# A change to a kernel

A Trainium2 kernel in Tile for eight cores. Each change is traced through the code before it is run; then its result is given, and at the end why.

## The inputs

From the reference program:

~~~python
kernel_name = 'mk_adaln_d1_jaxref_r2_3463e7'
~~~

The reference program's inputs, by name, type and shape, before any split over the cores:

~~~text
L0_attn_x: bfloat16 [4, 2048, 512]
L0_attn_Wq: bfloat16 [512, 512]
L0_attn_bq: bfloat16 [512]
L0_attn_Wk: bfloat16 [512, 512]
L0_attn_bk: bfloat16 [512]
L0_attn_Wv: bfloat16 [512, 512]
L0_attn_bv: bfloat16 [512]
L0_attn_Wo: bfloat16 [512, 512]
L0_attn_bo: bfloat16 [512]
L0_ffn_Wg: bfloat16 [512, 16]
L0_ffn_bg: bfloat16 [16]
L0_ffn_W1: bfloat16 [16, 512, 2048]
L0_ffn_b1: bfloat16 [16, 2048]
L0_ffn_W2: bfloat16 [16, 2048, 512]
L0_ffn_b2: bfloat16 [16, 512]
L0_c: bfloat16 [4, 512]
L0_wmod: bfloat16 [512, 3072]
~~~

## The kernel

This version passes the check below.

~~~python
import concourse.bass as bass
from concourse import mybir
from concourse.bass import IndirectOffsetOnAxis
BF = mybir.dt.bfloat16
F32 = mybir.dt.float32
I32 = mybir.dt.int32
I16 = mybir.dt.int16
U32 = mybir.dt.uint32
ALU = mybir.AluOpType
ACTF = mybir.ActivationFunctionType
AX = mybir.AxisListType
GROUPS = [list(range(8))]
ROW = 259
SCALE = 1.0 / 32 ** 0.5
EPS = 1e-5
ALL = ("core_a", "core_b", "hbm")
def input_shard_spec():
    return {
        "L0_wmod": (None, ALL),
        "L0_attn_Wq": (None, "hbm"),
        "L0_attn_Wk": (None, ("core_a", "core_b")),
        "L0_attn_Wv": (None, "hbm"),
        "L0_attn_Wo": (("core_a", "core_b"), None),
        "L0_ffn_W1": (ALL, None, None),
        "L0_ffn_b1": (ALL, None),
        "L0_ffn_W2": (ALL, None, None),
        "L0_ffn_b2": (ALL, None),
    }
def kernel(tc, ins, outs):
    nc = tc.nc
    V, S, G, T, SY = nc.vector, nc.scalar, nc.gpsimd, nc.tensor, nc.sync
    x4 = ins["L0_attn_x"]
    xflat = x4.rearrange("b l d -> (b l) d")
    out = outs[0].rearrange("b l d -> (b l) d")
    pid = nc.partition_id()
    xg = nc.dram_tensor("xg", [8192, ROW], I32)
    def after(later, earlier, why):
        tc.add_manual_dep(
            later.ins, earlier.ins.name,
            mybir.DependencyInfo(mybir.DependencyClass.Sync, mybir.DependencyReason.DATA), reason=why)
    with (
        tc.sbuf_pool(name="const", bufs=1) as cp,
        tc.sbuf_pool(name="wts", bufs=1) as wp,
        tc.psum_pool(name="ps", bufs=1) as ps,
    ):
        att = tc.sbuf_pool(name="att", bufs=2)
        kp = att.__enter__()
        S.preload_act_table_set("natural_log_exp_and_others")
        def early(shape, dt, name):
            return kp.tile(shape, dt, name=name, bufs=1)
        def tp_ps(shape, dt=BF):
            return ps.tile(shape, dt, name="tp", tag="tp", bufs=2)
        def mm_ps(shape, dt=F32):
            return ps.tile(shape, dt, name="mm", tag="mm", bufs=3)
        def sm_ps(shape, dt=F32):
            return ps.tile(shape, dt, name="sm", tag="sm", bufs=2)
        def load(eng, shape, name, src, dt=BF, pool=None):
            t = early(shape, dt, name) if pool is None else pool.tile(shape, dt, name=name)
            eng.dma_start(out=t[:], in_=src)
            return t
        def cols_of(name):
            return ins[name].rearrange("(t p) d -> p t d", p=128)
        c_sb = load(SY, [4, 512], "c_sb", ins["L0_c"][:, :])
        Wkq = load(S, [128, 4, 128], "Wkq", cols_of("L0_attn_Wk"))
        Wqh = load(S, [128, 4, 256], "Wqh", cols_of("L0_attn_Wq"))
        vr = early([40, 128], BF, "vr")
        SY.dma_start(out=vr[32:36, :], in_=ins["L0_attn_bq"].rearrange("(t p) -> t p", p=128))
        SY.dma_start(out=vr[36:40, :], in_=ins["L0_attn_bv"].rearrange("(t p) -> t p", p=128))
        SY.dma_start(out=vr[0:32, :], in_=ins["L0_ffn_b1"].rearrange("e (t p) -> (e t) p", p=128))
        wm = load(S, [128, 4, 384], "wm", cols_of("L0_wmod"))
        xt = early([128, 8, 512], BF, "xt")
        xv = xflat.rearrange("(j k p) d -> p j k d", k=8, p=128)
        def load_x(lo, hi, dep=None):
            d = SY.dma_start(out=xt[:, lo:hi, :], in_=xv[:, lo:hi, bass.ds(pid, 1), :])
            if dep is not None:
                after(d, dep, "later segments come behind the modulation")
        Woo = load(SY, [128, 512], "Woo", ins["L0_attn_Wo"][:, :])
        load_x(0, 2)
        Wvh = load(SY, [128, 4, 256], "Wvh", cols_of("L0_attn_Wv"))
        S_sb = load(SY, [64, 512], "S_sb", x4.rearrange("b (n s) d -> (b n) s d", s=128)[:, 0, :])
        bo1 = early([1, 512], BF, "bo1")
        Wg = cp.tile([128, 4, 16], BF, name="Wg")
        bg4 = early([4, 16], BF, "bg4")
        b2r = cp.tile([1, 2, 512], BF, name="b2r")
        def late_loads(dep):
            load_x(4, 8, dep)
            SY.dma_start(out=bo1[:], in_=ins["L0_attn_bo"].rearrange("(o d) -> o d", o=1))
            SY.dma_start(out=Wg[:], in_=ins["L0_ffn_Wg"].rearrange("(t p) e -> p t e", p=128))
            SY.dma_start(out=bg4[:], in_=ins["L0_ffn_bg"].rearrange("(o d) -> o d", o=1).to_broadcast([4, 16]))
            SY.dma_start(out=b2r[:], in_=ins["L0_ffn_b2"].rearrange("(o e) d -> o e d", o=1))
        W1s = [wp.tile([128, 4, 2048], BF, name="W1_%d" % e, bufs=1) for e in range(2)]
        W2s = [wp.tile([128, 16, 512], BF, name="W2_%d" % e, bufs=1) for e in range(2)]
        def load_w1(e, dep):
            for t in range(4):
                d = SY.dma_start(out=W1s[e][:, t, :], in_=ins["L0_ffn_W1"][e, t * 128:(t + 1) * 128, :])
                after(d, dep, "weights come behind the attention's loads")
        def load_w2(e, dep):
            for t in range(4):
                d = SY.dma_start(
                    out=W2s[e][:, t * 4:(t + 1) * 4, :],
                    in_=ins["L0_ffn_W2"][e, t * 512:(t + 1) * 512, :].rearrange("(t p) d -> p t d", p=128))
                after(d, dep, "weights come behind the attention's loads")
        def band(t, pat, lo, width, cm):
            G.affine_select(out=t, in_=t, pattern=pat, compare_op=ALU.is_ge, fill=0.0, base=lo, channel_multiplier=cm)
            G.affine_select(out=t, in_=t, pattern=[[-st, n] for st, n in pat], compare_op=ALU.is_ge, fill=0.0,
                            base=width - 1 - lo, channel_multiplier=-cm)
        ident = cp.tile([128, 128], BF, name="ident")
        with tc.high_priority():
            for one in (ident,):
                G.memset(one[:], 1.0)
                G.affine_select(out=one[:], in_=one[:], pattern=[[-1, 128]], compare_op=ALU.is_equal,
                                fill=0.0, base=0, channel_multiplier=1)
        warm = cp.tile([128, 512], BF, name="warm")
        V.memset(warm[:], 0.0)
        wps = ps.tile([128, 512], F32, name="warmps", tag="ix", bufs=1)
        for i in range(6):
            T.matmul(wps[:], lhsT=warm[:, 0:128], rhs=warm[:], start=True, stop=True)
        triu = cp.tile([128, 128], BF, name="triu")
        G.memset(triu[:], 1.0)
        G.affine_select(out=triu[:], in_=triu[:], pattern=[[1, 128]], compare_op=ALU.is_gt,
                        fill=0.0, base=0, channel_multiplier=-1)
        triun = cp.tile([128, 128], BF, name="triun")
        G.tensor_scalar(triun[:], triu[:], -1.0, None, op0=ALU.mult)
        nones = cp.tile([128, 128], BF, name="nones")
        G.memset(nones[:], -1.0)
        iorep = cp.tile([128, 2, 32, 16], I16, name="iorep")
        ones = cp.tile([128, 128], BF, name="ones")
        G.memset(ones[:], 1.0)
        epsb = cp.tile([128, 1], F32, name="epsb")
        G.memset(epsb[:], EPS)
        zer = cp.tile([128, 64], F32, name="zer")
        G.memset(zer[:], 0.0)
        iota_i = cp.tile([128, 128], I32, name="iota_i")
        G.iota(iota_i[:], pattern=[[1, 128]], base=0, channel_multiplier=0)
        selT = cp.tile([4, 4, 128], BF, name="selT")
        G.tensor_copy(selT[:], ident[0:4, 0:4].unsqueeze(2).to_broadcast([4, 4, 128]))
        bsel = cp.tile([4, 64], BF, name="bsel")
        G.memset(bsel[:], 1.0)
        band(bsel[:], [[1, 64]], 0, 16, -16)
        moff = cp.tile([4, 64], BF, name="moff")
        G.tensor_scalar(moff[:], bsel[:], -1.0, 1e30, op0=ALU.add, op1=ALU.mult)
        pid2 = cp.tile([128, 2], I32, name="pid2")
        V.tensor_copy(pid2[:], iota_i[:, bass.ds(pid * 2, 2)])
        own = cp.tile([64, 8, 1], BF, name="own")
        V.tensor_copy(own[:], ident[0:64, 0:64].rearrange("p (j k) -> p j k", k=8)[:, :, bass.ds(pid, 1)])
        selh = cp.tile([64, 8, 128], BF, name="selh")
        prow_i = cp.tile([128, 1], I32, name="prow_i")
        G.iota(prow_i[:], pattern=[[0, 1]], base=1, channel_multiplier=1)
        prow = cp.tile([128, 1], F32, name="prow")
        G.tensor_copy(prow[:], prow_i[:])
        G.tensor_copy(iorep[:, 0], iota_i[:, 0:32].unsqueeze(2).to_broadcast([128, 32, 16]))
        G.tensor_scalar(iorep[:, 1], iorep[:, 0], 32.0, None, op0=ALU.mult)
        blkf = cp.tile([128, 64], BF, name="blkf")
        G.tensor_copy(blkf[:], iota_i[:, 0:64])
        shift = cp.tile([32, 4, 128], BF, name="shift")
        G.memset(shift[:], 1.0)
        G.affine_select(out=shift[:], in_=shift[:], pattern=[[-32, 4], [1, 128]], compare_op=ALU.is_equal,
                        fill=0.0, base=0, channel_multiplier=-1)
        ET = mybir.EngineType
        order = tc.manual_schedule(engines={ET.PE, ET.DVE, ET.Activation, ET.Pool})
        order.__enter__()
        def rstd_of(dst, var, n, P=128):
            lnv = kp.tile([P, n], F32, name="lnv%d" % n, bufs=4)
            S.activation(lnv[:], var, ACTF.Ln, bias=epsb[0:P, :])
            S.activation(dst, lnv[:], ACTF.Exp, scale=-0.5)
        Mb = early([128, 8, 257], BF, "Mb")
        Nb = early([128, 8, 257], BF, "Nb")
        Mloc = early([128, 257], BF, "Mloc")
        Nloc = early([128, 257], BF, "Nloc")
        mod = early([128, 8, 12], F32, "mod")
        mymod = early([128, 3, 4], F32, "mymod")
        cc0 = tc.collective(replica_groups=GROUPS, shared_outs=[mod[:], Mb[:], Nb[:]], sems=3)
        cc = cc0.__enter__()
        modv = mod[:].rearrange("p r (k b) -> p (r k) b", b=4)
        nv = Nb[:].rearrange("p (c h) f -> p c h f", h=2)
        def ncols(it):
            return nv[:, :, it // 2, (it % 2) * 128:(it % 2) * 128 + 128]
        def mcol(i):
            return modv[:, 4 * i:4 * i + 4, :]
        cps0 = sm_ps([128, 4, 4], BF)
        for t in range(4):
            T.transpose(cps0[:, t, :], c_sb[:, t * 128:(t + 1) * 128], ident[0:4, 0:4])
        es = early([128, 4, 4], F32, "es")
        S.activation(es[:], cps0[:], ACTF.Exp, scale=-1.0)
        V.tensor_scalar(es[:], es[:], 1.0, None, op0=ALU.add)
        V.reciprocal(es[:], es[:])
        sT = early([128, 4, 4], F32, "sT")
        V.tensor_tensor(sT[:], es[:], cps0[:], op=ALU.mult)
        s2 = early([128, 4, 2, 4], BF, "s2")
        V.tensor_copy(s2[:, :, 0, :], sT[:])
        V.tensor_tensor(s2[:, :, 1, :], sT[:], s2[:, :, 0, :], op=ALU.subtract)
        vps = tp_ps([128, 40])
        T.transpose(vps[:], vr[:], ident[0:40, 0:40])
        vcol = cp.tile([128, 40], F32, name="vcol")
        S.copy(vcol[:], vps[:])
        b8 = cp.tile([128, 8], BF, name="b8")
        V.tensor_copy(b8[:], vcol[:, 32:40])
        def keep_warm(n):
            for _ in range(n):
                T.matmul(wps[:], lhsT=warm[:, 0:128], rhs=warm[:], start=True, stop=True)
        def product(dst, left, right, bias, loc, sem):
            p = mm_ps([128, 257])
            for it in range(2):
                for et in range(4):
                    T.matmul(p[:, it * 128:(it + 1) * 128], lhsT=left[:, et, it * 128:(it + 1) * 128], rhs=right[:, et, :],
                             start=et == 0, stop=et == 3)
            for et in range(4):
                T.matmul(p[:, 256:257], lhsT=right[:, et, :], rhs=b8[:, bias + et:bias + et + 1], start=et == 0, stop=et == 3)
            S.copy(loc[:], p[:])
            return cc.remote_dma_broadcast_einops(dst[:], loc[:], remote_sem=sem, repeat="R p f -> S p R f")
        inc_m = product(Mb, Wqh, Wkq, 0, Mloc, cc.sems[1])
        mps = sm_ps([128, 3, 2, 4])
        for k in range(3):
            for t in range(4):
                T.matmul(mps[:, k, :, :].rearrange("p s b -> p (s b)"), lhsT=wm[:, t, k * 128:(k + 1) * 128],
                         rhs=s2[:, t, :, :].rearrange("p s b -> p (s b)"), start=t == 0, stop=t == 3)
        load_x(2, 4, V.tensor_reduce(mymod[:], mps[:].rearrange("p k s b -> p k b s"), axis=AX.X, op=ALU.add))
        inc_mod = cc.remote_dma_broadcast_einops(
            mod[:], mymod[:].rearrange("p k b -> p (k b)"), remote_sem=cc.sems[0], repeat="R p f -> S p R f")
        wop = tp_ps([128, 4, 128])
        for et in range(4):
            T.transpose(wop[:, et, :], Woo[:, et * 128:(et + 1) * 128], ident[:])
        WoTo = early([128, 4, 128], BF, "WoTo")
        mvs = early([128, 8, 2], F32, "mvs")
        rs1 = early([128, 8], F32, "rs1")
        xhs = {}
        hT = early([128, 4, 8, 128], BF, "hT")
        def ln1_stats(j):
            st = kp.tile([128, 6], F32, name="st", bufs=4)
            V.bn_stats(st[:], xt[:, j, :])
            V.bn_aggr(mvs[:, j, :], st[:])
        def ln1_xh(j, eng):
            xhs[j] = kp.tile([128, 512], BF, name="xh", bufs=6)
            eng.tensor_scalar(xhs[j][:], xt[:, j, :], mvs[:, j, 0:1], rs1[:, j:j + 1], op0=ALU.subtract, op1=ALU.mult)
        def ln1_t(j):
            p = tp_ps([128, 4, 128])
            for t in range(4):
                T.transpose(p[:, t, :], xhs[j][:, t * 128:(t + 1) * 128], ident[:])
            return p
        def ln1_part(j, eng, p, ts):
            b = j // 2
            for t in ts:
                sc, bi = ca1[:, t, b:b + 1], modv[:, t, b:b + 1]
                if eng is S:
                    S.activation(hT[:, t, j, :], p[:, t, :], ACTF.Identity, bias=bi, scale=sc)
                else:
                    V.tensor_scalar(hT[:, t, j, :], p[:, t, :], sc, bi, op0=ALU.mult, op1=ALU.add)
        ca1 = cp.tile([128, 4, 4], F32, name="ca1")
        cb1 = cp.tile([128, 4, 4], F32, name="cb1")
        cbT = cp.tile([128, 4, 4], BF, name="cbT")
        sbT = cp.tile([128, 4, 4], BF, name="sbT")
        gT = cp.tile([128, 2, 4, 4], BF, name="gT")
        gab = early([4, 512], BF, "gab")
        def pair_rstd(j):
            rstd_of(rs1[:, j:j + 2], mvs[:, j:j + 2, 1], 2)
        V.tensor_copy(WoTo[:], wop[:])
        ln1_stats(0)
        ln1_stats(1)
        inc_n = product(Nb, Wvh, WoTo, 4, Nloc, cc.sems[2])
        pair_rstd(0)
        stS = kp.tile([64, 6], F32, name="stS")
        V.bn_stats(stS[:], S_sb[:])
        mvS = kp.tile([64, 2], F32, name="mvS")
        V.bn_aggr(mvS[:], stS[:])
        rsS = kp.tile([64, 1], F32, name="rsS")
        rstd_of(rsS[:], mvS[:, 1:2], 1, 64)
        ln1_xh(0, V)
        ln1_xh(1, V)
        V.tensor_scalar(S_sb[:], S_sb[:], mvS[:, 0:1], rsS[:], op0=ALU.subtract, op1=ALU.mult)
        t0, t1 = ln1_t(0), ln1_t(1)
        G.tensor_copy(selh[:], own[:].to_broadcast([64, 8, 128]))
        pS = sm_ps([128, 4, 64], BF)
        for t in range(4):
            T.transpose(pS[:, t, :], S_sb[:, t * 128:(t + 1) * 128], ident[0:64, 0:64])
        cc.wait_inc(cc.sems[0], inc_mod, acquire=[mod[:]])
        V.tensor_scalar(ca1[:], mcol(1), 1.0, None, op0=ALU.add)
        ln1_part(0, V, t0, range(4))
        ln1_part(1, S, t1, range(4))
        keep_warm(4)
        cc.wait_inc(cc.sems[1], inc_m, acquire=[Mb[:]])
        kb = cp.tile([128, 4], F32, name="kb")
        got_m = V.tensor_scalar(kb[:], Mb[:].rearrange("p (c h) f -> p c h f", h=2)[:, :, 0, 256], SCALE, None, op0=ALU.mult)
        late_loads(got_m)
        load_w1(0, got_m)
        load_w2(0, got_m)
        load_w1(1, got_m)
        hST = early([128, 4, 64], BF, "hST")
        hSf = early([128, 4, 4, 16], F32, "hSf")
        V.tensor_tensor(hSf[:], pS[:].rearrange("p t (b n) -> p t b n", b=4),
                        ca1[:].unsqueeze(3).to_broadcast([128, 4, 4, 16]), op=ALU.mult)
        V.tensor_tensor(hST[:].rearrange("p t (b n) -> p t b n", b=4), hSf[:],
                        mcol(0).unsqueeze(3).to_broadcast([128, 4, 4, 16]), op=ALU.add)
        g2 = modv.rearrange("p (w z) b -> p w z b", w=2)[:, :, 8:12, :]
        gm = early([128, 2, 4, 4], F32, "gm")
        gs = early([128, 2, 4, 4], F32, "gs")
        V.scalar_tensor_tensor(gm[:], g2, -1.0, g2, op0=ALU.mult, op1=ALU.max)
        V.tensor_scalar(gs[:], g2, 0.0, -0.5, op0=ALU.is_ge, op1=ALU.add)
        V.tensor_scalar(gm[:], gm[:], 0.25, 2.0, op0=ALU.max, op1=ALU.mult)
        V.tensor_tensor(gT[:], gm[:], gs[:], op=ALU.mult)
        WgB = cp.tile([128, 4, 4, 16], BF, name="WgB")
        G.tensor_scalar(cb1[:], mcol(4), 1.0, None, op0=ALU.add)
        G.tensor_copy(sbT[:], mcol(3))
        G.tensor_copy(cbT[:], cb1[:])
        for b in range(4):
            G.tensor_tensor(WgB[:, b, :, :], Wg[:], cb1[:, :, b:b + 1].to_broadcast([128, 4, 16]), op=ALU.mult)
        qTs = {}
        def mblock(it, jt):
            return Mb[:, 2 * jt + it // 2, (it % 2) * 128:(it % 2) * 128 + 128]
        def q_half(p, b, half, k):
            if half == 0 and k == 0:
                qTs[b] = kp.tile([128, 4, 256], BF, name="qT", bufs=3)
            jt = 2 * half + k
            for it in range(4):
                T.matmul(p[:, k, :], lhsT=mblock(it, jt),
                         rhs=hT[:, it, 2 * b:2 * b + 2, :].rearrange("p a s -> p (a s)"), start=it == 0, stop=it == 3)
        def q_out(p, b, half):
            for k in range(2):
                jt = 2 * half + k
                S.activation(qTs[b][:, jt, :], p[:, k, :], ACTF.Identity, bias=kb[:, jt:jt + 1], scale=SCALE)
        def make_q(b, half):
            p = mm_ps([128, 2, 256])
            q_half(p, b, half, 0)
            q_half(p, b, half, 1)
            q_out(p, b, half)
        def softmax_a(sc, P, n, tag):
            nb = kp.tile([P, 1], F32, name="nb" + tag)
            V.tensor_reduce(nb[:], sc, axis=AX.X, op=ALU.max, negate=True)
            sm = kp.tile([P, 1], F32, name="smm" + tag)
            ex = kp.tile([P, n], F32, name="ex" + tag)
            S.activation(ex[:], sc, ACTF.Exp, bias=nb[:], accum_out=sm[:])
            return ex, sm
        def softmax_b(dst, ex, sm):
            V.reciprocal(sm[:], sm[:])
            V.tensor_scalar(dst, ex[:], sm[:], None, op0=ALU.mult)
        live = [dict() for _ in range(8)]
        def scores(a):
            d = live[a]
            ba, s = divmod(a, 2)
            sc = sm_ps([128, 128])
            for it in range(4):
                T.matmul(sc[:], lhsT=qTs[ba][:, it, s * 128:(s + 1) * 128], rhs=hT[:, it, a, :], start=it == 0, stop=it == 3)
            d["ex"], d["sm"] = softmax_a(sc[:], 128, 128, "a")
        make_q(0, 0)
        make_q(0, 1)
        ln1_stats(2)
        ln1_stats(3)
        pair_rstd(2)
        qsp = sm_ps([128, 4, 64])
        for jt in range(4):
            for it in range(4):
                T.matmul(qsp[:, jt, :], lhsT=mblock(it, jt), rhs=hST[:, it, :], start=it == 0, stop=it == 3)
        qS = early([128, 4, 64], BF, "qS")
        V.scalar_tensor_tensor(qS[:], qsp[:], SCALE, kb[:].unsqueeze(2).to_broadcast([128, 4, 64]), op0=ALU.mult, op1=ALU.add)
        gap = tp_ps([4, 512])
        for t in range(4):
            T.transpose(gap[:, t * 128:(t + 1) * 128], gT[:, 0, t, :], ident[:])
        scores(0)
        ln1_xh(2, V)
        ln1_xh(3, V)
        S.copy(gab[:], gap[:])
        gps = sm_ps([64, 64])
        for it in range(4):
            T.matmul(gps[:], lhsT=qS[:, it, :], rhs=hST[:, it, :], start=it == 0, stop=False)
        T.matmul(gps[:], lhsT=bsel[:], rhs=moff[:], start=False, stop=True)
        ag = early([64, 64], BF, "ag")
        exg, smg = softmax_a(gps[:], 64, 64, "g")
        t2 = ln1_t(2)
        gbcs = []
        def gate_rows(b):
            p = mm_ps([128, 512])
            T.matmul(p[:], lhsT=selT[:, b, :], rhs=gab[:], start=True, stop=True)
            gbc = early([128, 512], BF, "gbc%d" % b)
            if b == 0:
                V.tensor_copy(gbc[:], p[:])
            else:
                S.copy(gbc[:], p[:])
            gbcs.append(gbc)
        cc.wait_inc(cc.sems[2], inc_n, acquire=[Nb[:]])
        cc0.__exit__(None, None, None)
        vsp = mm_ps([64, 512])
        for it in range(4):
            T.matmul(vsp[:], lhsT=hST[:, it, :], rhs=ncols(it), start=it == 0, stop=it == 3)
        softmax_b(ag[:], exg, smg)
        gate_rows(0)
        t3 = ln1_t(3)
        g8 = mm_ps([64, 512])
        T.matmul(g8[:], lhsT=bsel[:], rhs=gab[:], start=True, stop=True)
        ga8 = early([64, 512], BF, "ga8")
        nbp = sm_ps([1, 512], BF)
        for c in range(4):
            T.transpose(nbp[:, c * 128:(c + 1) * 128], Nb[:, 2 * c, 256:257], ident[:])
        rrow = early([1, 512], BF, "rrow")
        V.scalar_tensor_tensor(rrow[:], nbp[:], 2.0, bo1[:], op0=ALU.mult, op1=ALU.add)
        agp = sm_ps([64, 64], BF)
        T.transpose(agp[:], ag[:], ident[0:64, 0:64])
        agT = early([64, 64], BF, "agT")
        V.tensor_copy(agT[:], agp[:])
        vS = early([64, 512], BF, "vS")
        S.copy(vS[:], vsp[:])
        S.copy(ga8[:], g8[:])
        ln1_part(3, S, t3, range(4))
        R = early([64, 512], BF, "R")
        def head_rows():
            rp8 = mm_ps([64, 512])
            T.matmul(rp8[:], lhsT=ones[0:1, 0:64], rhs=rrow[:], start=True, stop=False)
            T.matmul(rp8[:], lhsT=agT[:], rhs=vS[:], start=False, stop=True)
            V.tensor_tensor(R[:], rp8[:], ga8[:], op=ALU.mult)
        def late_stats(e):
            ln1_stats(e)
            rstd_of(rs1[:, e:e + 1], mvs[:, e, 1:2], 1)
        tab = cp.tile([4, 3, 512], BF, name="tab")
        def table_rows():
            for k, src in enumerate((cbT[:], sbT[:], gT[:, 1])):
                p = tp_ps([4, 512])
                for t in range(4):
                    T.transpose(p[:, t * 128:(t + 1) * 128], src[:, t, :], ident[:])
                S.copy(tab[:, k, :], p[:])
        lhi = cp.tile([4, 16], BF, name="lhi")
        llo = cp.tile([4, 16], BF, name="llo")
        def gate_bias():
            lps = sm_ps([4, 16])
            for it in range(4):
                T.matmul(lps[:], lhsT=sbT[:, it, :], rhs=Wg[:, it, :], start=it == 0, stop=it == 3)
            lrow = cp.tile([4, 16], F32, name="lrow")
            V.tensor_tensor(lrow[:], lps[:], bg4[:], op=ALU.add)
            V.tensor_copy(lhi[:], lrow[:])
            V.tensor_tensor(llo[:], lrow[:], lhi[:], op=ALU.subtract)
        ln1_part(2, V, t2, range(4))
        late_stats(4)
        xr = cp.tile([128, 8, ROW], I32, name="xr")
        Ejs = [cp.tile([128, 8], U32, name="E%d" % j) for j in range(8)]
        mk = cp.tile([128, 2, 64], BF, name="mk")
        cum = cp.tile([128, 2, 65], BF, name="cum")
        G.memset(cum[:, 0, 0:1], -4.0)
        G.memset(cum[:, 1, 0:1], 4.0)
        G.memset(cum[0:1, 1, 0:1], 5.0)
        slots = cp.tile([32, 64], F32, name="slots")
        G.memset(slots[:], 0.0)
        metas = [xr[:, j, 256:259].bitcast(F32) for j in range(8)]
        x1s = [xr[:, j, 0:256].bitcast(BF) for j in range(8)]
        def tick(t):
            a, ba = t, t // 2
            d = live[a]
            b = t - 1 if t >= 1 else None
            c = t - 2 if t >= 2 else None
            e = t + 4 if t < 4 else None
            at = kp.tile([128, 128], BF, name="at")
            softmax_b(at[:], d["ex"], d["sm"])
            if e is not None:
                ln1_xh(e, V)
            if c is not None:
                second_t(c)
            if t < 6:
                qp = mm_ps([128, 2, 256])
                q_half(qp, t // 2 + 1, t % 2, 0)
                q_half(qp, t // 2 + 1, t % 2, 1)
            p = tp_ps([128, 128])
            T.transpose(p[:], at[:], ident[:])
            atT = kp.tile([128, 128], BF, name="atT")
            S.copy(atT[:], p[:])
            if t < 6:
                q_out(qp, t // 2 + 1, t % 2)
            if b is not None:
                second_stats(b)
            if t == 7:
                route_pos(2, 2)
            if e is not None:
                te = ln1_t(e)
                ln1_part(e, V, te, (2, 3))
            vp = mm_ps([128, 512])
            for it in range(4):
                T.matmul(vp[:], lhsT=hT[:, it, a, :], rhs=ncols(it), start=it == 0, stop=it == 3)
            if t == 0:
                head_rows()
            if e is not None:
                ln1_part(e, S, te, (0, 1))
            if t < 3:
                late_stats(t + 5)
            if t == 1:
                gate_bias()
            if c is not None:
                logits(c)
            v = kp.tile([128, 512], BF, name="v")
            V.tensor_tensor(v[:], vp[:], gbcs[ba][:], op=ALU.mult)
            if t < 7:
                scores(a + 1)
            if t == 5:
                route_pos(0, 2)
            if t == 6:
                route_slots(0, 2)
            op = mm_ps([128, 512])
            T.matmul(op[:], lhsT=ident[:], rhs=xt[:, a, :], start=True, stop=False)
            T.matmul(op[:], lhsT=selh[:, a, :], rhs=R[:], start=False, stop=False)
            T.matmul(op[:], lhsT=atT[:], rhs=v[:], start=False, stop=True)
            if c is not None:
                choose(c)
            S.copy(x1s[a], op[:])
            if b is not None:
                second_norm(b)
            if c is not None:
                V.reciprocal(metas[c][:, 2:3], live[c]["sm2"][:])
                send_rows(c)
            if t in (1, 3, 5):
                gate_rows((t + 1) // 2)
            if t == 4:
                route_mask(0, 2)
            if t == 5:
                route_keys(0, 2)
                route_first(0, 2)
                route_second(0, 2)
            if t == 6:
                route_mask(2, 2)
            if t == 7:
                route_keys(2, 2)
                route_first(2, 2)
                route_second(2, 2)
            if t >= 5:
                arrive(t - 5)
                bases(1, None)
        def second_t(c):
            xh2T = kp.tile([128, 4, 128], BF, name="xh2T")
            p = tp_ps([128, 4, 128])
            for q in range(4):
                T.transpose(p[:, q, :], live[c]["xh2"][:, q * 128:(q + 1) * 128], ident[:])
            S.copy(xh2T[:], p[:])
            live[c]["xh2T"] = xh2T
        def second_stats(b):
            st = kp.tile([128, 6], F32, name="st", bufs=4)
            V.bn_stats(st[:], x1s[b])
            V.bn_aggr(metas[b][:, 0:2], st[:])
            rstd_of(metas[b][:, 1:2], metas[b][:, 1:2], 1)
        def logits(c):
            lp = sm_ps([128, 16])
            for q in range(4):
                T.matmul(lp[:], lhsT=live[c]["xh2T"][:, q, :], rhs=WgB[:, c // 2, q, :], start=q == 0, stop=False)
            T.matmul(lp[:], lhsT=selT[:, c // 2, :], rhs=lhi[:], start=False, stop=False)
            T.matmul(lp[:], lhsT=selT[:, c // 2, :], rhs=llo[:], start=False, stop=True)
            live[c]["lp"] = lp
        def choose(c):
            lp = live[c]["lp"]
            m8 = kp.tile([128, 8], F32, name="m8")
            i8 = kp.tile([128, 8], U32, name="i8", bufs=3)
            V.max_with_indices(m8[:], i8[:], lp[:])
            nm = kp.tile([128, 1], F32, name="nm")
            V.tensor_scalar(nm[:], m8[:, 0:1], -1.0, None, op0=ALU.mult)
            ex2 = kp.tile([128, 16], F32, name="ex2")
            sm2 = kp.tile([128, 1], F32, name="sm2")
            S.activation(ex2[:], lp[:], ACTF.Exp, bias=nm[:], accum_out=sm2[:])
            live[c]["sm2"] = sm2
            live[c]["inc"] = cc.remote_dma_broadcast_einops(
                Ejs[c][:], i8[:, 0:1], remote_sem=cc.sems[c], repeat="R p f -> S p (R f)")
        def tail():
            second_t(6)
            second_stats(7)
            route_slots(2, 2)
            route_mask(4, 2)
            second_norm(7)
            logits(6)
            route_pos(4, 2)
            choose(6)
            V.reciprocal(metas[6][:, 2:3], live[6]["sm2"][:])
            second_t(7)
            route_keys(4, 2)
            route_first(4, 2)
            logits(7)
            choose(7)
            send_rows(6)
            V.reciprocal(metas[7][:, 2:3], live[7]["sm2"][:])
            send_rows(7)
            table_rows()
            arrive(3)
            bases(1, live[4]["seen"])
            route_second(4, 2)
            route_slots(4, 2)
            route_mask(6, 2)
            route_pos(6, 2)
            route_keys(6, 2)
            route_first(6, 2)
            route_second(6, 2, True)
            for j in range(4, 8):
                arrive(j)
            bases(5, live[6]["seen"])
        def second_norm(b):
            live[b]["xh2"] = kp.tile([128, 512], BF, name="xh2", bufs=3)
            V.tensor_scalar(live[b]["xh2"][:], x1s[b], metas[b][:, 0:1], metas[b][:, 1:2], op0=ALU.subtract, op1=ALU.mult)
        def send_rows(c):
            live[c]["incx"] = cc.remote_dma_broadcast_einops(
                xg[c * 1024:(c + 1) * 1024, :], xr[:, c, :], remote_sem=cc.sems[8 + c], repeat="R p f -> S (R p) f")
        def route_mask(j, n):
            w, bl = 8 * n, slice(8 * j, 8 * (j + n))
            for k in range(n):
                cc.wait_inc(cc.sems[j + k], live[j + k]["inc"], acquire=[Ejs[j + k][:]])
                live[j]["seen"] = V.tensor_tensor(
                    mk[:, :, 8 * (j + k):8 * (j + k + 1)], Ejs[j + k][:].unsqueeze(1).to_broadcast([128, 2, 8]),
                    pid2[:].unsqueeze(2).to_broadcast([128, 2, 8]), op=ALU.is_equal)
            for e in range(2):
                V.tensor_tensor_scan(cum[:, e, 8 * j + 1:8 * j + w + 1], mk[:, e, bl], zer[:, 0:w],
                                     cum[:, e, 8 * j:8 * j + 1], op0=ALU.add, op1=ALU.add)
        def route_pos(j, n):
            w, bl = 8 * n, slice(8 * j, 8 * (j + n))
            rp = ps.tile([128, 2, w], F32, name="rp", tag="ix", bufs=1)
            for e, (tri, one) in enumerate(((triun, nones), (triu, ones))):
                T.matmul(rp[:, e, :], lhsT=tri[:], rhs=mk[:, e, bl], start=True, stop=False)
                T.matmul(rp[:, e, :], lhsT=one[:], rhs=cum[:, e, bl], start=False, stop=True)
            live[j]["pos"] = rp
        def route_keys(j, n):
            w, bl = 8 * n, slice(8 * j, 8 * (j + n))
            ks = kp.tile([128, 2, w], F32, name="ks", bufs=1)
            V.tensor_tensor(ks[:], live[j]["pos"][:], mk[:, :, bl], op=ALU.mult)
            ki = kp.tile([128, w], I16, name="ki", bufs=1)
            V.scalar_tensor_tensor(ki[:], ks[:, 0, :], -1.0, ks[:, 1, :], op0=ALU.add, op1=ALU.add)
            lo = kp.tile([128, w], I16, name="lo", bufs=1)
            V.tensor_scalar(lo[:], ki[:], 31, None, op0=ALU.bitwise_and)
            hi = kp.tile([128, w], I16, name="hi", bufs=1)
            V.tensor_tensor(hi[:], ki[:], lo[:], op=ALU.subtract)
            live[j]["hl"] = hi, lo
        def route_first(j, n):
            w = 8 * n
            hi, lo = live[j]["hl"]
            oh = kp.tile([128, 32, w], BF, name="oh", bufs=1)
            V.tensor_tensor(oh[:], hi[:].unsqueeze(1).to_broadcast([128, 32, w]), iorep[:, 1], op=ALU.is_equal)
            A = kp.tile([128, 32, w], BF, name="A", bufs=1)
            V.tensor_tensor(A[:], lo[:].unsqueeze(1).to_broadcast([128, 32, w]), iorep[:, 0], op=ALU.is_equal)
            live[j]["A"], live[j]["oh"] = A, oh
        def route_second(j, n, aside=False):
            w, bl = 8 * n, slice(8 * j, 8 * (j + n))
            oh = live[j]["oh"]
            Bm = kp.tile([128, 64, w], BF, name="Bm", bufs=1)
            V.tensor_tensor(Bm[:, 32:64, :], oh[:], blkf[:, bl].unsqueeze(1).to_broadcast([128, 32, w]), op=ALU.mult)
            if aside:
                S.activation(Bm[:, 0:32, :], oh[:], ACTF.Copy, scale=prow[:])
            else:
                V.tensor_scalar(Bm[:, 0:32, :], oh[:], prow[:], None, op0=ALU.mult)
            live[j]["B"] = Bm
        def slot_sums(j, n):
            A, Bm = live[j]["A"], live[j]["B"]
            ips = ps.tile([32, 64], F32, name="ips", tag="ix", bufs=1)
            for i in range(8 * n):
                T.matmul(ips[:], lhsT=A[:, :, i], rhs=Bm[:, :, i], start=i == 0, stop=i == 8 * n - 1)
            return ips
        def route_slots(j, n):
            V.tensor_tensor(slots[:], slots[:], slot_sums(j, n)[:], op=ALU.add)
        def arrive(j):
            xgj = xg[j * 1024:(j + 1) * 1024, :]
            cc.wait_inc(cc.sems[8 + j], live[j]["incx"], acquire=[xgj])
        pieces = iter(range(32))
        def bases(n, behind):
            for _, c in zip(range(n), pieces):
                base(c, behind)
        def base(c, behind):
            rows = slice(c * 256, (c + 1) * 256)
            d = SY.dma_start(out=out[rows, :], in_=xg[rows, 0:256].bitcast(BF), cond=(pid == 0))
            if behind is not None:
                after(d, behind, "base rows come behind the exchange")
        with tc.collective(replica_groups=GROUPS, shared_outs=[xg[:, :]] + [e[:] for e in Ejs], sems=16) as cc:
            for t in range(8):
                tick(t)
            tail()
        slb = cp.tile([32, 2, 8, 4], BF, name="slb")
        V.tensor_tensor(slb[:], slots[:].rearrange("p (v q h) -> p v q h", v=2, h=4),
                        slot_sums(6, 2)[:].rearrange("p (v q h) -> p v q h", v=2, h=4), op=ALU.add)
        ip2 = sm_ps([128, 2, 8])
        for h in range(4):
            T.matmul(ip2[:], lhsT=shift[:, h, :], rhs=slb[:, :, :, h], start=h == 0, stop=h == 3)
        ipv = cp.tile([128, 8], F32, name="ipv")
        V.tensor_scalar(ipv[:], ip2[:, 1, :], 128.0, None, op0=ALU.mult)
        idp = cp.tile([128, 8], F32, name="idp")
        V.tensor_tensor(idp[:], ip2[:, 0, :], ipv[:], op=ALU.add)
        bad = cp.tile([128, 8], F32, name="bad")
        V.tensor_scalar(bad[:], idp[:], 0.5, 16384.0, op0=ALU.is_lt, op1=ALU.mult)
        idx = cp.tile([128, 8], I32, name="idx")
        V.scalar_tensor_tensor(idx[:], idp[:], -1.0, bad[:], op0=ALU.add, op1=ALU.add)
        att.__exit__(None, None, None)
        late = tc.sbuf_pool(name="late", bufs=2, reuse_waits="tile")
        kp = late.__enter__()
        wps = ps.tile([128, 512], F32, name="warmps", tag="ix", bufs=1)
        keep_warm(3)
        gts = []
        for q in range(8):
            gt = kp.tile([128, ROW], I32, name="gt%d" % q, bufs=1)
            after(G.memset(gt[:], 0), live[6]["seen"], "gathers' tiles come behind the routing's sends")
            gts.append(gt)
        for q in range(8):
            gath = G.indirect_dma_start(out=gts[q][:], out_offset=None, in_=xg[:, :],
                                        in_offset=IndirectOffsetOnAxis(ap=idx[:, q:q + 1], axis=0),
                                        bounds_check=8191, oob_is_err=False)
            bases(1, gath)
        bases(32, gath)
        load_w2(1, gath)
        bti = cp.tile([128, 8], I32, name="bti")
        V.tensor_scalar(bti[:], idx[:], 11, None, op0=ALU.arith_shift_right)
        ohb = cp.tile([128, 8, 4], BF, name="ohb")
        V.tensor_tensor(ohb[:], bti[:].unsqueeze(2).to_broadcast([128, 8, 4]),
                        iota_i[:, 0:4].unsqueeze(1).to_broadcast([128, 8, 4]), op=ALU.is_equal)
        obp = tp_ps([4, 8, 128])
        for q in range(8):
            T.transpose(obp[:, q, :], ohb[:, q, :], ident[:])
        obT = cp.tile([4, 8, 128], BF, name="obT")
        V.tensor_copy(obT[:], obp[:])
        keep_warm(2)
        idall = kp.tile([128, 8, 8], I32, name="idall", bufs=1)
        yas = [kp.tile([128, 8, 512], BF, name="ya%d" % q, bufs=1) for q in range(8)]
        b2bc = []
        for e in range(2):
            p = sm_ps([128, 512])
            T.matmul(p[:], lhsT=ones[0:1, :], rhs=b2r[:, e, :], start=True, stop=True)
            row = cp.tile([128, 512], BF, name="b2bc%d" % e)
            S.copy(row[:], p[:])
            b2bc.append(row)
        def prep(q, dummies=0):
            meta = gts[q][:, 256:259].bitcast(F32)
            pc = sm_ps([128, 512])
            T.matmul(pc[:], lhsT=obT[:, q, :], rhs=tab[:, 0, :], start=True, stop=True)
            cbt = kp.tile([128, 512], BF, name="cbt")
            S.copy(cbt[:], pc[:])
            pb = sm_ps([128, 512])
            T.matmul(pb[:], lhsT=obT[:, q, :], rhs=tab[:, 1, :], start=True, stop=True)
            sbt = kp.tile([128, 512], BF, name="sbt")
            S.copy(sbt[:], pb[:])
            xq = kp.tile([128, 512], BF, name="xq")
            V.tensor_scalar(xq[:], gts[q][:, 0:256].bitcast(BF), meta[:, 0:1], meta[:, 1:2], op0=ALU.subtract, op1=ALU.mult)
            h1 = kp.tile([128, 512], BF, name="h1")
            V.tensor_tensor(h1[:], xq[:], cbt[:], op=ALU.mult)
            h2 = kp.tile([128, 512], BF, name="h2")
            V.tensor_tensor(h2[:], h1[:], sbt[:], op=ALU.add)
            keep_warm(2 * dummies)
            p = tp_ps([128, 4, 128])
            for t in range(4):
                T.transpose(p[:, t, :], h2[:, t * 128:(t + 1) * 128], ident[:])
            hT = kp.tile([128, 4, 128], BF, name="hT", bufs=3)
            S.copy(hT[:], p[:])
            keep_warm(dummies)
            pg = sm_ps([128, 512])
            T.matmul(pg[:], lhsT=obT[:, q, :], rhs=tab[:, 2, :], start=True, stop=True)
            gbt = kp.tile([128, 512], F32, name="gbt", bufs=2)
            S.activation(gbt[:], pg[:], ACTF.Copy, scale=meta[:, 2:3])
            z = kp.tile([128, 512], F32, name="z", bufs=2)
            V.tensor_tensor(z[:], gbt[:], b2bc[q // 4][:], op=ALU.mult)
            V.tensor_tensor(z[:], z[:], gts[q][:, 0:256].bitcast(BF), op=ALU.add)
            return hT, gbt, z
        with tc.collective(replica_groups=GROUPS, shared_outs=[idall[:]] + [y[:] for y in yas], sems=8) as cc:
            nxt = prep(0, 2)
            order.__exit__(None, None, None)
            for q in range(8):
                e, i = divmod(q, 4)
                hT, gbt, z = nxt
                if q < 7:
                    nxt = prep(q + 1)
                aT = kp.tile([128, 16, 128], BF, name="aT")
                for hg in range(4):
                    p = mm_ps([128, 4, 128])
                    for h in range(4):
                        ht = hg * 4 + h
                        for t in range(4):
                            T.matmul(p[:, h, :], lhsT=W1s[e][:, t, ht * 128:(ht + 1) * 128], rhs=hT[:, t, :], start=t == 0, stop=t == 3)
                    for h in range(4):
                        ht = hg * 4 + h
                        bcol = vcol[:, e * 16 + ht:e * 16 + ht + 1]
                        if h % 2:
                            S.activation(aT[:, ht, :], p[:, h, :], ACTF.Relu, bias=bcol)
                        else:
                            V.tensor_scalar(aT[:, ht, :], p[:, h, :], bcol, 0.0, op0=ALU.add, op1=ALU.max)
                p = mm_ps([128, 512])
                for ht in range(16):
                    T.matmul(p[:], lhsT=aT[:, ht, :], rhs=W2s[e][:, ht, :], start=ht == 0, stop=ht == 15)
                y1 = kp.tile([128, 512], F32, name="y1")
                V.tensor_tensor(y1[:], p[:], gbt[:], op=ALU.mult)
                y2 = kp.tile([128, 512], BF, name="y2")
                V.tensor_tensor(y2[:], y1[:], z[:], op=ALU.add)
                inc = 0
                if q == 0:
                    inc += cc.remote_dma_broadcast_einops(idall[:], idx[:], remote_sem=cc.sems[0], repeat="R p f -> S p R f")
                inc += cc.remote_dma_broadcast_einops(yas[q][:], y2[:], remote_sem=cc.sems[q], repeat="R p f -> S p R f")
                cc.wait_inc(cc.sems[q], inc, acquire=[yas[q][:]] + ([idall[:]] if q == 0 else []))
                for r in range(8):
                    sc_i = G.indirect_dma_start(out=out[:, :], out_offset=IndirectOffsetOnAxis(ap=idall[:, r, q:q + 1], axis=0),
                                                in_=yas[q][:, r, :], in_offset=None, bounds_check=8191, oob_is_err=False)
                    tc.declare_no_dep(sc_i.ins, group="sc", reason="rows of distinct tokens")
                    tc.add_to_no_dep_group("sc", sc_i.ins)
        late.__exit__(None, None, None)
~~~

## The check

Each version is built for the chip and then run in the instruction-level simulator with its race detector on. The run must end, and the outputs must be finite and agree with the reference within bounds. A version can fail by a data race, a semaphore race, a deadlock, NaN or inf, wrong values, a read of memory that it has not written, or a refusal by the build. The simulator fills memory that was never written with NaN and refuses most reads of bytes that still belong to an earlier tile. Tile gives a tile its slot at its first write; tiles of one tag take their slots in the order in which the code first writes them, while other ready work may be reordered; a deadlock over slots is found when the kernel is built.

## Change 1, to the kernel above

~~~diff
--- before.py
+++ after.py
@@ -366,6 +366,9 @@
         exg, smg = softmax_a(gps[:], 64, 64, "g")
         t2 = ln1_t(2)
         gbcs = []
+        def late_stats(e):
+            ln1_stats(e)
+            rstd_of(rs1[:, e:e + 1], mvs[:, e, 1:2], 1)
         def gate_rows(b):
             p = mm_ps([128, 512])
             T.matmul(p[:], lhsT=selT[:, b, :], rhs=gab[:], start=True, stop=True)
@@ -380,34 +383,33 @@
         vsp = mm_ps([64, 512])
         for it in range(4):
             T.matmul(vsp[:], lhsT=hST[:, it, :], rhs=ncols(it), start=it == 0, stop=it == 3)
+        late_stats(4)
         softmax_b(ag[:], exg, smg)
-        gate_rows(0)
-        t3 = ln1_t(3)
-        g8 = mm_ps([64, 512])
-        T.matmul(g8[:], lhsT=bsel[:], rhs=gab[:], start=True, stop=True)
-        ga8 = early([64, 512], BF, "ga8")
+        vS = early([64, 512], BF, "vS")
+        S.copy(vS[:], vsp[:])
         nbp = sm_ps([1, 512], BF)
         for c in range(4):
             T.transpose(nbp[:, c * 128:(c + 1) * 128], Nb[:, 2 * c, 256:257], ident[:])
         rrow = early([1, 512], BF, "rrow")
-        V.scalar_tensor_tensor(rrow[:], nbp[:], 2.0, bo1[:], op0=ALU.mult, op1=ALU.add)
         agp = sm_ps([64, 64], BF)
         T.transpose(agp[:], ag[:], ident[0:64, 0:64])
         agT = early([64, 64], BF, "agT")
         V.tensor_copy(agT[:], agp[:])
-        vS = early([64, 512], BF, "vS")
-        S.copy(vS[:], vsp[:])
+        V.scalar_tensor_tensor(rrow[:], nbp[:], 2.0, bo1[:], op0=ALU.mult, op1=ALU.add)
+        g8 = mm_ps([64, 512])
+        T.matmul(g8[:], lhsT=bsel[:], rhs=gab[:], start=True, stop=True)
+        ga8 = early([64, 512], BF, "ga8")
         S.copy(ga8[:], g8[:])
+        t3 = ln1_t(3)
         ln1_part(3, S, t3, range(4))
+        gate_rows(0)
+        ln1_part(2, V, t2, range(4))
         R = early([64, 512], BF, "R")
         def head_rows():
             rp8 = mm_ps([64, 512])
             T.matmul(rp8[:], lhsT=ones[0:1, 0:64], rhs=rrow[:], start=True, stop=False)
             T.matmul(rp8[:], lhsT=agT[:], rhs=vS[:], start=False, stop=True)
             V.tensor_tensor(R[:], rp8[:], ga8[:], op=ALU.mult)
-        def late_stats(e):
-            ln1_stats(e)
-            rstd_of(rs1[:, e:e + 1], mvs[:, e, 1:2], 1)
         tab = cp.tile([4, 3, 512], BF, name="tab")
         def table_rows():
             for k, src in enumerate((cbT[:], sbT[:], gT[:, 1])):
@@ -425,8 +427,6 @@
             V.tensor_tensor(lrow[:], lps[:], bg4[:], op=ALU.add)
             V.tensor_copy(lhi[:], lrow[:])
             V.tensor_tensor(llo[:], lrow[:], lhi[:], op=ALU.subtract)
-        ln1_part(2, V, t2, range(4))
-        late_stats(4)
         xr = cp.tile([128, 8, ROW], I32, name="xr")
         Ejs = [cp.tile([128, 8], U32, name="E%d" % j) for j in range(8)]
         mk = cp.tile([128, 2, 64], BF, name="mk")
@@ -450,28 +450,43 @@
                 ln1_xh(e, V)
             if c is not None:
                 second_t(c)
-            if t < 6:
+            vp = mm_ps([128, 512])
+            def values():
+                for it in range(4):
+                    T.matmul(vp[:], lhsT=hT[:, it, a, :], rhs=ncols(it), start=it == 0, stop=it == 3)
+            def queries():
                 qp = mm_ps([128, 2, 256])
                 q_half(qp, t // 2 + 1, t % 2, 0)
                 q_half(qp, t // 2 + 1, t % 2, 1)
+                return qp
+            if t == 0:
+                values()
+            elif t < 6:
+                qp = queries()
             p = tp_ps([128, 128])
             T.transpose(p[:], at[:], ident[:])
             atT = kp.tile([128, 128], BF, name="atT")
             S.copy(atT[:], p[:])
-            if t < 6:
+            if 0 < t < 6:
                 q_out(qp, t // 2 + 1, t % 2)
             if b is not None:
                 second_stats(b)
-            if t == 7:
-                route_pos(2, 2)
+            if t in (5, 7):
+                route_pos(t - 5, 2)
+                route_keys(t - 5, 2)
+                route_first(t - 5, 2)
+            if t == 6:
+                route_second(0, 2)
             if e is not None:
                 te = ln1_t(e)
                 ln1_part(e, V, te, (2, 3))
-            vp = mm_ps([128, 512])
-            for it in range(4):
-                T.matmul(vp[:], lhsT=hT[:, it, a, :], rhs=ncols(it), start=it == 0, stop=it == 3)
-            if t == 0:
+            if t > 0:
+                values()
+            else:
+                keep_warm(2)
                 head_rows()
+                qp = queries()
+                q_out(qp, 1, 0)
             if e is not None:
                 ln1_part(e, S, te, (0, 1))
             if t < 3:
@@ -484,8 +499,6 @@
             V.tensor_tensor(v[:], vp[:], gbcs[ba][:], op=ALU.mult)
             if t < 7:
                 scores(a + 1)
-            if t == 5:
-                route_pos(0, 2)
             if t == 6:
                 route_slots(0, 2)
             op = mm_ps([128, 512])
@@ -504,16 +517,8 @@
                 gate_rows((t + 1) // 2)
             if t == 4:
                 route_mask(0, 2)
-            if t == 5:
-                route_keys(0, 2)
-                route_first(0, 2)
-                route_second(0, 2)
             if t == 6:
                 route_mask(2, 2)
-            if t == 7:
-                route_keys(2, 2)
-                route_first(2, 2)
-                route_second(2, 2)
             if t >= 5:
                 arrive(t - 5)
                 bases(1, None)
@@ -552,34 +557,41 @@
         def tail():
             second_t(6)
             second_stats(7)
-            route_slots(2, 2)
-            route_mask(4, 2)
+            logits(6)
+            choose(6)
             second_norm(7)
-            logits(6)
-            route_pos(4, 2)
-            choose(6)
             V.reciprocal(metas[6][:, 2:3], live[6]["sm2"][:])
             second_t(7)
-            route_keys(4, 2)
-            route_first(4, 2)
+            route_second(2, 2)
             logits(7)
             choose(7)
             send_rows(6)
+            route_slots(2, 2)
             V.reciprocal(metas[7][:, 2:3], live[7]["sm2"][:])
             send_rows(7)
-            table_rows()
+            route_mask(4, 2)
+            route_pos(4, 2)
+            route_keys(4, 2)
+            route_first(4, 2)
             arrive(3)
             bases(1, live[4]["seen"])
             route_second(4, 2)
+            route_mask(6, 1)
+            route_pos(6, 1)
             route_slots(4, 2)
-            route_mask(6, 2)
-            route_pos(6, 2)
-            route_keys(6, 2)
-            route_first(6, 2)
-            route_second(6, 2, True)
+            route_keys(6, 1)
+            route_first(6, 1)
+            route_second(6, 1)
+            table_rows()
+            route_slots(6, 1)
+            route_mask(7, 1)
+            route_pos(7, 1)
+            route_keys(7, 1)
+            route_first(7, 1)
+            route_second(7, 1, True)
             for j in range(4, 8):
                 arrive(j)
-            bases(5, live[6]["seen"])
+            bases(5, live[7]["seen"])
         def second_norm(b):
             live[b]["xh2"] = kp.tile([128, 512], BF, name="xh2", bufs=3)
             V.tensor_scalar(live[b]["xh2"][:], x1s[b], metas[b][:, 0:1], metas[b][:, 1:2], op0=ALU.subtract, op1=ALU.mult)
@@ -598,7 +610,7 @@
                                      cum[:, e, 8 * j:8 * j + 1], op0=ALU.add, op1=ALU.add)
         def route_pos(j, n):
             w, bl = 8 * n, slice(8 * j, 8 * (j + n))
-            rp = ps.tile([128, 2, w], F32, name="rp", tag="ix", bufs=1)
+            rp = sm_ps([128, 2, w])
             for e, (tri, one) in enumerate(((triun, nones), (triu, ones))):
                 T.matmul(rp[:, e, :], lhsT=tri[:], rhs=mk[:, e, bl], start=True, stop=False)
                 T.matmul(rp[:, e, :], lhsT=one[:], rhs=cum[:, e, bl], start=False, stop=True)
@@ -618,9 +630,9 @@
             w = 8 * n
             hi, lo = live[j]["hl"]
             oh = kp.tile([128, 32, w], BF, name="oh", bufs=1)
-            V.tensor_tensor(oh[:], hi[:].unsqueeze(1).to_broadcast([128, 32, w]), iorep[:, 1], op=ALU.is_equal)
+            V.tensor_tensor(oh[:], hi[:].unsqueeze(1).to_broadcast([128, 32, w]), iorep[:, 1, :, 0:w], op=ALU.is_equal)
             A = kp.tile([128, 32, w], BF, name="A", bufs=1)
-            V.tensor_tensor(A[:], lo[:].unsqueeze(1).to_broadcast([128, 32, w]), iorep[:, 0], op=ALU.is_equal)
+            V.tensor_tensor(A[:], lo[:].unsqueeze(1).to_broadcast([128, 32, w]), iorep[:, 0, :, 0:w], op=ALU.is_equal)
             live[j]["A"], live[j]["oh"] = A, oh
         def route_second(j, n, aside=False):
             w, bl = 8 * n, slice(8 * j, 8 * (j + n))
@@ -658,7 +670,7 @@
             tail()
         slb = cp.tile([32, 2, 8, 4], BF, name="slb")
         V.tensor_tensor(slb[:], slots[:].rearrange("p (v q h) -> p v q h", v=2, h=4),
-                        slot_sums(6, 2)[:].rearrange("p (v q h) -> p v q h", v=2, h=4), op=ALU.add)
+                        slot_sums(7, 1)[:].rearrange("p (v q h) -> p v q h", v=2, h=4), op=ALU.add)
         ip2 = sm_ps([128, 2, 8])
         for h in range(4):
             T.matmul(ip2[:], lhsT=shift[:, h, :], rhs=slb[:, :, :, h], start=h == 0, stop=h == 3)
@@ -678,7 +690,7 @@
         gts = []
         for q in range(8):
             gt = kp.tile([128, ROW], I32, name="gt%d" % q, bufs=1)
-            after(G.memset(gt[:], 0), live[6]["seen"], "gathers' tiles come behind the routing's sends")
+            after(G.memset(gt[:], 0), live[7]["seen"], "gathers' tiles come behind the routing's sends")
             gts.append(gt)
         for q in range(8):
             gath = G.indirect_dma_start(out=gts[q][:], out_offset=None, in_=xg[:, :],
~~~

### Trace

1. Hunks in order.
   - `late_stats` is defined earlier.
   - The block after `vsp` is reordered: `late_stats(4)`, `vS`, `nbp`, `agp`, `rrow`, `g8`, `t3`, `gate_rows(0)` and `ln1_part(2)` (tags sm, mm, tp).
   - The old definition of `late_stats` and the old two calls are removed.
   - `tick` gets `values()` and `queries()`. Tick 0 computes `vp` first and `qp` last, with `keep_warm(2)` (tag ix).
   - Routing calls move inside ticks 5 to 7.
   - `tail` is reordered, and blocks 6 and 7 are split into `n=1` calls.
   - `rp` moves from tag ix to tag sm.
   - `iorep` is sliced `0:w`.
   - `slot_sums(7, 1)` replaces `slot_sums(6, 2)`, and `live[7]["seen"]` replaces `live[6]["seen"]`.

2. Preamble, names and data. `late_stats(4)` now precedes `softmax_b(ag...)`. It reads `xt[:, 4, :]`, loaded by `load_x(4, 8, dep)` behind `got_m`, a DVE instruction much earlier in the text. Nothing that load needs comes later. `rs1[:, 4:5]` exists before `ln1_xh(4, V)` in tick 0. `vS` is declared before its copy, and `rrow` and `ga8` before their writes; all are written before `head_rows`.

3. Preamble, sm slots (2). Could `nbp` and `agp` hold both while a reader is stuck? Before them come `sc` of `scores(0)` and `gps`. Both are read by `softmax_a` (DVE reduce, ACT exp), earlier in the text. PE writes `nbp`, then `agp`, which needs `ag` from `softmax_b`, earlier on DVE. DVE then runs `agT` and `rrow`; neither waits on a later PE instruction. Both slots free themselves.

4. Preamble, tp slots (2). The first writes go `gap`, `t2`, `t3`. `t3` needs `gap`'s slot, freed by `S.copy(gab[:], gap[:])` before it. `t3` is read by `ln1_part(3, S, ...)` and `t2` by `ln1_part(2, V, ...)`, which now follows `gate_rows(0)`. No tp tile is written between `t3` and that read; the next is `p` of tick 0. So `t2` may live longer without blocking anything.

5. Tick 0, mm slots (3). First writes: `vsp`, `g8`, gate `p`, `vp`, `rp8`, `qp`, `op`. `vp` takes the slot of `vsp` (freed by `S.copy(vS...)`), `rp8` that of `g8` (freed by `S.copy(ga8...)`), and `qp` that of the gate tile (freed by `V.tensor_copy(gbc...)`). `op` needs one of the slots of `vp`, `rp8` and `qp` free: `V.tensor_tensor(v[:], vp[:], gbcs[ba][:]...)`, which frees that of `vp`, stands before it and waits only on `vp` and `gbcs[0]`. `R` is computed earlier on DVE from `rp8`. No cycle. `vp`'s `tile()` call is now above `qp`'s in later ticks, but the slot comes at first write, so tick 3 still goes `qp`, `vp`, `op`.

6. Python scoping in `tick`. `queries` has its own local `qp` and returns it. `vp` is a closure over the tick's tile. `hT` and `wps` are cells of `kernel`, rebound only after the collective. At t=0, `q_out(qp, 1, 0)` matches `q_half(qp, 0 // 2 + 1, 0, ...)`; at t=3, b=2 and half=1 on both sides; at t=6 and 7 neither runs. `qTs[1]` is created in tick 0 at half 0, k 0; half 1 follows in tick 1, before `scores(2)`. Queries for b=1 read `hT[:, it, 2:4, :]`, written by both `ln1_part` calls in the preamble.

7. `keep_warm(2)` in tick 0 writes `wps`, the sole ix tile. Does another ix tile already hold the slot? `rp` has left that tag, and the first `ips` comes at tick 6. `wps` is still the owner.

8. `rp` on sm: ticks 5 to 7. Tick 5 writes `rp`, `lp` of c=3, then `sc` of `scores(6)`. Earlier holders were `lp` of c=2, read by `choose(2)`, and `sc` of `scores(5)`, read in `softmax_a`, both in tick 4. `route_keys(0, 2)` reads `rp` at once on DVE, so `sc` gets its slot while `lp` waits for `choose(3)`. Tick 7 writes `rp`, then `lp` of c=5. In the bank, element 0's group ends before element 1's `start=True`; the Trainium skill's PSUM page says that flag clears bits, not data, so the finished sum stays.

9. Single-buffer routing tiles. `oh` and `A` for 0 are written in tick 5. Tick 6 runs `route_second(0, 2)` and then `route_slots(0, 2)`, the last readers of `oh`, `A` and `Bm`. Tick 7 rewrites `oh` and `A` for 2. In the tail `route_second(2, 2)` needs `Bm` free (tick 6), and `route_slots(2, 2)` precedes `route_first(4, 2)`. `route_slots(4, 2)` stands before `route_first(6, 1)`, and `route_slots(6, 1)` before `route_first(7, 1)`. Each reuse follows its last reader in the text. `hi`, `lo`, `ki` and `ks` likewise: `route_first(4, 2)` precedes `route_keys(6, 1)`.

10. Waits and masks. `route_mask(0, 2)` in tick 4 needs `choose(0)` and `choose(1)` (ticks 2, 3). `route_mask(2, 2)` in tick 6 needs ticks 4 and 5. `route_mask(4, 2)` needs `choose(4)` and `choose(5)` from ticks 6 and 7. Masks 6 and 7 follow `choose(7)`. Each `cc.sems[j]` is still waited once with its own `inc`, and every core sends before it waits, so splitting adds no wait.

11. Values with w=8. For j=6, `bl` is 48:56; the scan starts from `cum[:, e, 48:49]`, written by mask 4 (columns 33 to 48), and fills 49 to 56. For j=7 it starts from 56 and fills 57 to 64, inside 65. `iorep[:, 1, :, 0:8]` is [128, 32, 8], the shape of `oh`; its values are constant over the last axis. `Bm` is [128, 64, 8] and `slot_sums` runs i=0..7. Sums cover 0-1, 2-3, 4-5 and 6 in `slots`, with 7 added in `slb`: all eight blocks once.

12. Does a smaller tile under the same name break the tag? A tag is sized to its largest tile, and `lnv1` already comes in 64 and 128 partitions.

13. Tail data. `second_t(6)` has `xh2` from tick 7. `second_norm(7)` follows `second_stats(7)` and precedes `second_t(7)`. Reciprocals for 6 and 7 precede their `send_rows`. `live[4]["seen"]` is set before `bases(1, ...)`. `live[7]["seen"]` waits on the `Ejs[7]` compare, as the old last compare of `route_mask(6, 2)` did. sm order is `lp6`, `lp7`, `rp4`, `rp6`, `rp7`, `ip2`, each read before the second one after it. `table_rows` fills `tab` long before `prep`.

14. Weighing. No slot cycle, missing write or lost block was found. The riskiest new access is `rp` of block 6 in the shared sm slots, written before `route_slots(4, 2)`; it is closed by `V.tensor_tensor(ks[:], live[j]["pos"][:], ...)`, which frees the `rp` of block 4 earlier. The change should pass.

Verdict before the run: it passes the check (chance of passing: 88 in 100).

### Result

The version passed the check.

## Why change 1 passed

A near version deadlocked:

~~~text
concourse.bass_interp.DeadlockException: Deadlock detected!
Tile ips_1318 (needed by I-1319, InstMatmult from kernel.py::651) is waiting for a slot of tag 'ix' of pool 'ps' (bufs=1); all of that tag's slots are held by rp_1313.
If the tiles on a line above must be live at the same time, raise bufs= for their tag or give some of them another tag.
Core 0, ins I-1320, InstMatmult from kernel.py::651 deadlocked waiting for instruction I-1319, InstMatmult from kernel.py::651 to start in instruction I-1320
Core 0, ins I-1321, InstMatmult from kernel.py::651 deadlocked waiting for instruction I-1320, InstMatmult from kernel.py::651 to start in instruction I-1321
[cut]
~~~

From that version to this one:

~~~diff
--- before.py
+++ after.py
@@ -611,5 +611,5 @@
         def route_pos(j, n):
             w, bl = 8 * n, slice(8 * j, 8 * (j + n))
-            rp = ps.tile([128, 2, w], F32, name="rp", tag="ix", bufs=1)
+            rp = sm_ps([128, 2, w])
             for e, (tri, one) in enumerate(((triun, nones), (triu, ones))):
                 T.matmul(rp[:, e, :], lhsT=tri[:], rhs=mk[:, e, bl], start=True, stop=False)
~~~

The riskiest place is in `tail`, where `route_pos(6, 1)` now stands before `route_slots(4, 2)`, and `route_keys(6, 1)`, the only reader of that `rp`, comes after both. With `rp` on tag `ix` (bufs=1), the `ips` of `slot_sums(4, 2)` could not get a slot until `V.tensor_tensor(ks[:], live[j]["pos"][:], ...)` had read `rp`. Under `tc.manual_schedule` that DVE instruction follows the `slots` addition, which waits for `ips`: a cycle.

The near version printed this: `ips_1318` is "waiting for a slot of tag 'ix' of pool 'ps' (bufs=1)", held by `rp_1313`. The message does not name the call, but the code leaves only one: in `tail`, `route_slots(4, 2)` is the only `route_slots` that stands between a `route_pos` and its `route_keys`.

The line that prevents it is `rp = sm_ps([128, 2, w])`. Tag `sm` has two slots, and `lp6`, `lp7`, `rp` of 4, 6 and 7 and `ip2` are each read before the second tile after them is written. The kernel before the change kept `rp` on `ix` safely because `route_keys` always ran between a `route_pos` and the next `route_slots`.

The deciding rule is in the message and the code: a reader that releases a one-slot tag must not wait on the slot's next holder.

On a chip. No chip run of this version is shown, and a pass in the simulator leaves that open.

The trace in hindsight. The forecast was right. Step 13 decided it with its order `lp6`, `lp7`, `rp4`, `rp6`, `rp7`, `ip2`. 

Step 14 named the right place, `rp` of block 6 before `route_slots(4, 2)`. Its closing line only frees the block 4 tile, though. What matters is that `rp` and `ips` no longer share `ix`. The trace noted the move in steps 1, 7 and 8 but never tested the one-slot cycle it removes, so its reason is partial.

The columns of step 11 recount correctly: 33 to 48, 49 to 56, 57 to 64. The pass settles the slot questions of steps 3, 4, 5 and 8. No step rested on left-out lines.

To carry over. When a reordering puts one tile's producer before another tile's full use and moves the first tile's reader after it, check whether both share a one-slot tag; if so, the reader may be queued behind the very instruction that waits for the slot.
